# A change to a kernel

A Trainium2 kernel in raw Bass. Each change is traced through the code before it is run; then its result is given, and at the end why.

## The inputs

From the reference program:

~~~python
kernel_name = 'mk_flamingo_gated_d1_seqx_r2_7133c5'
~~~

The reference program's inputs, by name, type and shape:

~~~text
x: float32 [16, 256, 512]
ctx_1024: float32 [16, 256, 512]
g_xattn: float32 [1]
g_ffn: float32 [1]
L0_xattn_igate_kernel: float32 [1536, 8]
L0_xattn_igate_bias: float32 [8]
L0_xattn_fgate_kernel: float32 [1536, 8]
L0_xattn_fgate_bias: float32 [8]
L0_ffn_w_gate: float32 [2048, 512]
L0_ffn_w_up: float32 [2048, 512]
L0_ffn_w_down: float32 [512, 2048]
~~~

## The kernel

This version passes the check below. Parts that the changes do not touch are left out, as marked.

~~~python
from contextlib import ExitStack
import concourse.bass as bass
from concourse import mybir
F32 = mybir.dt.float32
F16 = mybir.dt.float16
BF16 = mybir.dt.bfloat16
ALU = mybir.AluOpType
ACT = mybir.ActivationFunctionType
AX_X = mybir.AxisListType.X
P = 128
MAGIC32 = 12582912.0
MAGIC16 = 1536.0
LN_EPS = 1e-5
QUANT_EPS = 1e-5
NORM_EPS = 1e-6
RMS_EPS = 1e-6
LOWEST = -3.0e38
STAT_K, RSTD_K, Q_K = 4, 2, 2
GATE_K, POST_K, LN2_K = 3, 11, 13
QUANT_K = 6
GATES, CUMSUM, A_ROWS, MAX_COLS = 0, 1, 2, 3
FULL = 4
HEAD_TILES = 2
GATE_TILES = 4
def gated_block(nc, x, ctx_t, ctx_v, small_in, w_gate, w_up, w_down, max_rows, out):
    B, S, D = x.shape
    NH = 8
    HD = D // NH
    FF = w_gate.shape[1]
    T = S // P
    KD = D // P
    KF = FF // P
    CH = 512
    NC = FF // CH
    NP = NH // 2
    VW = HD + 1
    LAST = B - 1
    assert T == 2 and KD == 4 and NC == 4 and NH == 8 and KF == 16 and B % 2 == 0
    with ExitStack() as stack:
        def sb(name, shape, dt):
            return stack.enter_context(nc.sbuf_tensor(name, shape, dt))
        def psum(name, shape, dt):
            return stack.enter_context(nc.psum_tensor(name, shape, dt))
        def sem(name):
            return stack.enter_context(nc.semaphore(name))
# ... lines 46 to 113 left out
        HW = FF + 512
# ... lines 115 to 117 left out
        hqT = stage[1][:, FF * 3:FF * 3 + FF // 2].bitcast(BF16).rearrange("p (k s) -> p k s", s=P)
# ... lines 119 to 129 left out
        abh = [ab[i][:, :].bitcast(F16) for i in range(2)]
# ... lines 131 to 149 left out
        a_full = [sem(f"a_full{i}") for i in range(2)]
        a_free = [sem(f"a_free{i}") for i in range(2)]
# ... lines 152 to 177 left out
        y_full = sem("y_full")
        o_ready = sem("o_ready")
        out_done = [sem(f"out_done{i}") for i in range(T)]
        def at(n, *batches):
            return isinstance(n, int) and n in batches
        ITER = 8
        STEPS = [(b, b + 1 if b < LAST else None, b + 2 if b + 1 < LAST else None) for b in range(B)]
        def bank_order():
            uses = [("column", 0, 0), ("column", 1, 0)] + [("score", 0, kd) for kd in range(KD)] + [("token", 0, 0)]
            for b, n, m in STEPS:
                if n is not None:
                    uses += [("score", n, kd) for kd in range(KD)]
                if m is not None:
                    uses.append(("column", m, 0))
                if b > 0:
                    uses.append(("hidden", b - 1, 1))
                uses.append(("hidden", b, 0))
                if n is not None:
                    uses.append(("token", n, 0))
            uses.append(("hidden", LAST, 1))
            return {use: k for k, use in enumerate(uses)}
        def row_order():
            uses = [("gate", m, i) for m in range(2) for i in range(4)] + [("head", 0, p) for p in range(NP)]
            for b, n, m in STEPS:
                if n is not None:
# ... lines 203 to 206 left out
        BANK, ROWS = bank_order(), row_order()
        MID = B // 2
# ... lines 209 to 212 left out
        def score_use(n, i):
            return bank_use("score", n, i)
        def hidden_use(b, t):
            return bank_use("hidden", b, t)
        def column_use(n):
            return bank_use("column", n, 0)
# ... lines 219 to 232 left out
        PW = FF * D // P // 4
        WINV, WSUM = (3, 6, 11), (1, 4, 9)
# ... lines 235 to 243 left out
        def schedule(eng, step):
            step(0, 1, 2, 0)
            with eng.Fori(0, (B - 4) // 2) as j:
                step(2 * j + 1, 2 * j + 2, 2 * j + 3, 1)
                step(2 * j + 2, 2 * j + 3, 2 * j + 4, 0)
            step(LAST - 2, LAST - 1, LAST, 1)
            step(LAST - 1, LAST, None, 0)
            step(LAST, None, None, 1)
        @block.sync
        def _(sp):
            sp.dma_start(small[:, :], small_in).then_inc(small_ready, 16)
            def keys(n, par):
                sp.dma_start(xs[par][:, :, :], x[bass.ds(n, 1), :, :].rearrange("o (t p) d -> p (o t) d", p=P)).then_inc(x_in[par], 16)
                sp.dma_start(cT[par][:, :, :], ctx_t[bass.ds(n, 1), :, :].rearrange("o (k p) s -> p (o k) s", p=P)).then_inc(ct_in[par], 16)
            def padded_values(n, par):
                sp.dma_start(values[par][:, :, :, :],
                             ctx_v[bass.ds(n, 1), :, :, :].rearrange("o (t p) h v -> p (o t) h v", p=P)).then_inc(v_in[par], 16)
            def weights(m, w, first, last):
                wv = w.rearrange("(k p) f -> p k f", p=P)
                for i in range(first, last):
                    if m == 2:
                        sp.wait_ge(w_ready[0], i + 1)
                        src = wv[:, KD * i:KD * (i + 1), :]
                    else:
                        src = wv[:, :, CH * i:CH * (i + 1)]
                    sp.dma_start(by_rows(weight_piece(m, i)), src).then_inc(w_in[m][i], 16)
            def load(n, par):
                for t in range(T):
                    sp.wait_ge(x2_ready[t], n - 1)
                keys(n, par)
                padded_values(n, par)
            def spread_max(m, par):
                sp.wait_ge(tp_free, gate_use(m, A_ROWS) + 1)
                alone(sp, sp_passed)
                sp.dma_start(max_rows[par], mrow[:, :]).then_inc(max_stored, 16)
                sp.wait_ge(max_stored, 16 * m + 16)
                alone(sp, sp_passed)
                sp.wait_ge(tp_full, FULL * (head_use(m - 1, NP - 1) + 1))
                alone(sp, sp_passed)
                sp.dma_start(dmat[:, :, 0:2, :],
                             max_rows[par:par + 1].to_broadcast([P, NH, S]).rearrange("p h (c s) -> p h c s", c=2)).then_inc(max_in, 16)
            def store(b, t):
                sp.wait_ge(o_ready, 2 * b + t + 1)
                sp.dma_start(out[bass.ds(b, 1), t * P:(t + 1) * P, :].rearrange("o p d -> p (o d)"), ot[t][:, :]).then_inc(out_done[t], 16)
            for n in range(2):
                keys(n, n)
            weights(0, w_gate, 0, 4)
            padded_values(0, 0)
            weights(1, w_up, 0, 4)
            padded_values(1, 1)
            weights(2, w_down, 0, 4)
            load(2, 0)
            def step(b, n, m, par):
                if m is not None:
                    spread_max(m, par)
                if not at(b, 0):
                    store(b - 1, 1)
                if m is not None and not at(m, LAST):
                    load(m + 1, 1 - par)
                store(b, 0)
            schedule(sp, step)
            store(LAST, 1)
            for t in range(T):
                sp.wait_ge(out_done[t], 16 * B)
        @block.gpsimd
        def _(gp):
# ... lines 310 to 326 left out
            def scale_weight(m, i):
                gp.wait_ge(winv_step, WINV[m])
                w = weight_piece(m, i)
                nc.gpsimd.tensor_scalar(w, w, winv[:, m:m + 1], MAGIC32, ALU.mult, ALU.add).then_inc(w_scaled[m], 1)
            def masks(n, p):
                gp.wait_ge(e_done, NP * n + p + 1)
                alone(gp, gp_passed)
                for e in range(2):
                    dv = dmat[:, 2 * p + e, 0:3:2, :]
                    nc.gpsimd.affine_select(out=dv, in_=dv, compare_op=ALU.is_ge, fill=0.0, base=0,
                                            pattern=[[0, 2], [1, P]], channel_multiplier=-1).then_inc(d_ready, 1)
            def residual(n, npar):
                gp.wait_ge(post_step, POST_K * n + 11)
                if not at(n, 0, 1):
                    gp.wait_ge(o_ready, 2 * n - 2)
                nc.gpsimd.tensor_tensor(x2[npar][:, 1, :], yo[:, 1, :], xs[npar][:, 1, :], ALU.add).then_inc(x2_ready[1], 1)
# ... lines 343 to 366 left out
            masks(0, 3)
            scale_weight(0, 2)
            scale_weight(0, 3)
            scale_weight(1, 0)
            residual(0, 0)
            for i in range(1, 4):
                scale_weight(1, i)
            token_factor(0, 0)
            masks(1, 0)
            masks(1, 1)
            def step(b, n, m, par):
                if n is not None:
                    masks(n, 2)
                    masks(n, 3)
                if at(b, 0):
                    scale_weight(2, 0)
                    scale_weight(2, 1)
                hidden_factor(b, 0)
                if n is not None:
                    residual(n, 1 - par)
                    token_factor(n, 1 - par)
                hidden_factor(b, 1)
                if m is not None:
                    masks(m, 0)
                    masks(m, 1)
            schedule(gp, step)
        @block.scalar
        def _(act):
            act.wait_ge(small_ready, 16)
            nc.scalar.activation(tanhs[:, :], tanhs[:, :], ACT.Tanh).then_inc(tanh_done, 1)
            nc.scalar.preload_act_table_set("natural_log_exp_and_others")
            def magnitudes(m, i, before):
                act.wait_ge(w_in[m][i], 16)
                if before:
                    act.wait_ge(asum_done[1], before)
                nc.scalar.activation(wdT[:, 0:KD, :], by_rows(weight_piece(m, i)), ACT.Abs, accum_out=asum[:, m, i:i + 1]).then_inc(asum_done[1], 1)
            def scale_weight(m, i):
                act.wait_ge(winv_step, WINV[m])
                w = weight_piece(m, i)
                nc.scalar.activation(w, w, ACT.Copy, scale=winv[:, m:m + 1], bias=MAGIC32).then_inc(w_scaled[m], 1)
            def sign_weight(m, i, scaled):
                act.wait_ge(w_scaled[m], scaled)
                nc.scalar.activation(ternary_piece(m, i), by_rows(weight_piece(m, i)), ACT.Sign,
                                     bias=minus_magic[:, :]).then_inc(w_ready[m], 1)
            def relu_square(b, t, c):
                k = 8 * b + 4 * t + c
                act.wait_ge(g_full, k + 1)
                if not (isinstance(k, int) and k < 2):
                    act.wait_ge(h_done, k - 1)
                nc.scalar.activation(relu[:, c % 2, :], gb[c % 2][:, :], ACT.Relu).then_inc(g_free, 1)
                act.wait_ge(g_free, k + 1)
                nc.scalar.activation(relu[:, c % 2, :], relu[:, c % 2, :], ACT.Square).then_inc(r2_ready, 1)
            def columns(m, dst, t):
                act.wait_ge(a_full[t], column_use(m) + 1)
                nc.scalar.activation(dst[:, :, t * P:(t + 1) * P],
                                     ab[t][:, :].rearrange("p (k s) -> p k s", s=P), ACT.Copy).then_inc(a_free[t], 1)
            def hidden_cols(b, t):
                if not (at(b, 0) and t == 0):
                    act.wait_ge(y_full, 2 * b + t)
                for e in range(2):
                    act.wait_ge(a_full[e], hidden_use(b, t) + 1)
                    nc.scalar.activation(hqT[:, e * KF // 2:(e + 1) * KF // 2, :], abh[e].rearrange("p (k s) -> p k s", s=P), ACT.Copy,
                                         bias=-MAGIC16).then_inc(a_free[e], 1)
            def quantise_high(b, t):
                act.wait_ge(quant_step, QUANT_K * (2 * b + t) + 5)
                nc.scalar.activation(hq[t][:, FF // 2:], h[t][:, FF // 2:FF], ACT.Copy, scale=hqs[:, t:t + 1],
                                     bias=MAGIC16).then_inc(hq_high, 1)
            def tokens(n, npar):
                for t in range(T):
                    act.wait_ge(a_full[t], token_use(n) + 1)
                    nc.scalar.activation(xqT[npar][:, t, :, :], abh[t][:, 0:D].rearrange("p (k s) -> p k s", s=P), ACT.Copy,
                                         bias=-MAGIC16).then_inc(a_free[t], 1)
            def exp_minus_max(n, npar):
                act.wait_ge(tp_free, gate_use(n, MAX_COLS) + 1)
                nc.scalar.activation(enm[npar][:, :, :], negm[:, :, :], ACT.Exp).then_inc(enm_ready, 1)
            def exponentials(n, p, npar):
                act.wait_ge(max_in, 16 * n + 16)
                for e in range(2):
                    hd = 2 * p + e
                    nc.scalar.activation(dmat[:, hd, 2, :], dmat[:, hd, 1, :], ACT.Exp,
                                         bias=a[npar][:, 1, hd:hd + 1], scale=-1.0).then_inc(e_low, 1)
                for e in range(2):
                    hd = 2 * p + e
                    act.wait_ge(e_low, NH * n + hd + 1)
                    dh = dmat[:, hd, 0:2, :].rearrange("p c s -> p (c s)")
                    last = nc.scalar.activation(dh, dh, ACT.Exp, bias=a[npar][:, 0, hd:hd + 1], scale=-1.0)
                last.then_inc(e_done, 1)
            def heads(n, p):
                if p == 0 and not at(n, 0):
                    act.wait_ge(ln2_step, LN2_K * n)
                act.wait_ge(tp_full, FULL * (head_use(n, p) + 1))
                nc.scalar.activation(ysb[:, :, 2 * p:2 * p + 2, :],
                                     tp[:, 0:T * 2 * VW].rearrange("p (t e v) -> p t e v", t=T, e=2),
                                     ACT.Copy).then_inc(tp_free, 1)
            def rstd_of(variances, logs, out_tile, step_sem, base):
                nc.scalar.activation(logs, variances, ACT.Ln, bias=eps_ln[:, :]).then_inc(step_sem, 1)
                act.wait_ge(step_sem, base + 1)
                nc.scalar.activation(out_tile, logs, ACT.Exp, scale=-0.5).then_inc(step_sem, 1)
            def squares(n):
                act.wait_ge(tp_free, head_use(n, NP - 1) + 1)
                for t in range(T):
                    nc.scalar.activation(ysq[:, t, :].rearrange("p (h d) -> p h d", d=HD), ysb[:, t, :, 0:HD],
                                         ACT.Square).then_inc(sq_ready, 1)
            def head_rms(n):
                act.wait_ge(post_step, POST_K * n + 8)
                nc.scalar.activation(lz[:, :, :], zz2[:, :, :], ACT.Ln, bias=eps_rms[:, :]).then_inc(rms_step, 1)
                act.wait_ge(rms_step, 2 * n + 1)
                nc.scalar.activation(rz[:, :, :], lz[:, :, :], ACT.Exp, scale=-0.5).then_inc(rms_step, 1)
            def attention_rstd(m):
                act.wait_ge(stat_step, STAT_K * m + 4)
                rstd_of(mv[:, :, 1], lnv[:, :], rstd[:, :], rstd_step, RSTD_K * m)
            def tokens_rstd(n):
                act.wait_ge(ln2_step, LN2_K * n + 4)
                rstd_of(mv2[:, :, 1], lnv2[:, :], rstd2[:, :], ln2_act, 2 * n)
            def quantise_second(n):
                act.wait_ge(ln2_step, LN2_K * n + 12)
                nc.scalar.activation(xq[:, 1, :], xm[:, 1, :], ACT.Copy, scale=qs[:, 1:2], bias=MAGIC16).then_inc(xq_ready, 1)
            def forget_gate(m):
                act.wait_ge(gate_step, GATE_K * m + 1)
                nc.scalar.activation(eabs[:, :, :], nabs[:, :, :], ACT.Exp).then_inc(gate_act, 1)
                act.wait_ge(gate_act, 2 * m + 1)
                nc.scalar.activation(lpe[:, :, :], eabs[:, :, :], ACT.Ln, bias=1.0).then_inc(gate_act, 1)
            def store_max(m):
                act.wait_ge(tp_free, gate_use(m, A_ROWS) + 1)
                act.dma_start(max_rows[m], mrow[:, :]).then_inc(max_stored, 16)
            def spread_max(m):
                act.wait_ge(max_stored, 16 * m + 16)
                if m == 1:
                    act.wait_ge(tp_full, FULL * (head_use(0, NP - 1) + 1))
                act.dma_start(dmat[:, :, 0:2, :],
                              max_rows[m:m + 1].to_broadcast([P, NH, S]).rearrange("p h (c s) -> p h c s", c=2)).then_inc(max_in, 16)
# ... lines 498 to 523 left out
            sign_weight(0, 0, 1)
            head_rms(0)
            sign_weight(0, 1, 2)
            tokens_rstd(0)
            quantise_second(0)
            sign_weight(0, 2, 3)
            tokens(0, 0)
            sign_weight(0, 3, 4)
            exponentials(1, 0, 1)
            exponentials(1, 1, 1)
            def step(b, n, m, par):
                npar = 1 - par
                prev = not at(b, 0)
                third = at(b, 0)
                if n is not None:
                    exponentials(n, 2, npar)
                    exponentials(n, 3, npar)
                relu_square(b, 0, 0)
                if n is not None:
                    heads(n, 0)
                if third:
                    magnitudes(2, 0, 4)
                relu_square(b, 0, 1)
                if m is not None:
                    attention_rstd(m)
                if n is not None:
                    heads(n, 1)
                if third:
                    magnitudes(2, 1, 5)
                relu_square(b, 0, 2)
                if n is not None:
                    heads(n, 2)
                    heads(n, 3)
                if m is not None:
                    for t in range(T):
                        columns(m, qT[par], t)
                relu_square(b, 0, 3)
                if n is not None:
                    squares(n)
                if prev:
                    hidden_cols(b - 1, 1)
                if third:
                    magnitudes(2, 2, 6)
                    magnitudes(2, 3, 7)
                if m is not None:
                    forget_gate(m)
                if n is not None:
                    head_rms(n)
                quantise_high(b, 0)
                relu_square(b, 1, 0)
                if third:
                    scale_weight(2, 2)
                    scale_weight(2, 3)
                    sign_weight(2, 0, 4)
                relu_square(b, 1, 1)
                if n is not None:
                    tokens_rstd(n)
                hidden_cols(b, 0)
                if third:
                    sign_weight(2, 1, 4)
                relu_square(b, 1, 2)
                if n is not None:
                    quantise_second(n)
                if m is not None:
                    exp_minus_max(m, par)
                if third:
                    sign_weight(2, 2, 4)
                    sign_weight(2, 3, 4)
                relu_square(b, 1, 3)
                if m is not None:
                    exponentials(m, 0, par)
                quantise_high(b, 1)
                if n is not None:
                    tokens(n, npar)
                if m is not None:
                    exponentials(m, 1, par)
            schedule(act, step)
            hidden_cols(LAST, 1)
        @block.vector
        def _(dve):
            def weight_scale(m):
                base = WINV[m] - 3
                dve.wait_ge(total_done, m + 1)
                nc.vector.tensor_reduce(wmean[:, m:m + 1], yb[:, 0:4], axis=AX_X, op=ALU.add).then_inc(winv_step, 1)
                dve.wait_ge(winv_step, base + 1)
                nc.vector.tensor_scalar(wmean[:, m:m + 1], wmean[:, m:m + 1], 1.0 / (FF * D), QUANT_EPS,
                                        ALU.mult, ALU.max).then_inc(winv_step, 1)
                dve.wait_ge(winv_step, base + 2)
                nc.vector.reciprocal(winv[:, m:m + 1], wmean[:, m:m + 1]).then_inc(winv_step, 1)
            def magnitudes(m, i):
                dve.wait_ge(w_in[m][i], 16)
                nc.vector.tensor_reduce(asum[:, m, i:i + 1], weight_piece(m, i), axis=AX_X, op=ALU.add,
                                        apply_absolute_value=True).then_inc(asum_done[0], 1)
            def round_weight(i):
                dve.wait_ge(w_scaled[1], i + 1)
                nc.vector.tensor_scalar(ternary_piece(1, i), by_rows(weight_piece(1, i)), MAGIC32, -1.0,
                                        ALU.subtract, ALU.max).then_inc(w_low, 1)
                dve.wait_ge(w_low, i + 1)
                nc.vector.tensor_scalar(ternary_piece(1, i), ternary_piece(1, i), 1.0, None, ALU.min).then_inc(w_ready[1], 1)
            def hidden(b, t, c):
                k = 8 * b + 4 * t + c
                dve.wait_ge(r2_ready, k + 1)
                dve.wait_ge(u_full, k + 1)
                nc.vector.tensor_tensor(h[t][:, c * CH:(c + 1) * CH], relu[:, c % 2, :], ub[c % 2][:, :],
                                        ALU.mult).then_inc(h_done, 1)
            def hidden_max(b, t, part):
                if part == 0:
                    dve.wait_ge(h_done, 8 * b + 4 * t + 3)
                    nc.vector.tensor_reduce(h[t][:, FF:FF + 1], h[t][:, 0:3 * CH], axis=AX_X, op=ALU.max,
                                            apply_absolute_value=True).then_inc(quant_step, 1)
                else:
                    dve.wait_ge(h_done, 8 * b + 4 * t + 4)
                    dve.wait_ge(quant_step, QUANT_K * (2 * b + t) + 1)
                    nc.vector.tensor_reduce(hmax[:, t:t + 1], h[t][:, 3 * CH:FF + 1], axis=AX_X, op=ALU.max,
                                            apply_absolute_value=True).then_inc(quant_step, 1)
            def hidden_scale(b, t, par):
                k = QUANT_K * (2 * b + t) + 2
                if t == 0:
                    dve.wait_ge(c3_ready, b + 1)
                dve.wait_ge(quant_step, k)
                if not (at(b, 0) and t == 0):
                    dve.wait_ge(dq_ready, 2 * b + t)
                nc.vector.tensor_scalar(hm1[:, t:t + 1], hmax[:, t:t + 1], c3[par][:, t:t + 1], QUANT_EPS,
                                        ALU.mult, ALU.max).then_inc(quant_step, 1)
                dve.wait_ge(quant_step, k + 1)
                nc.vector.reciprocal(rhm[:, t:t + 1], hm1[:, t:t + 1]).then_inc(quant_step, 1)
                dve.wait_ge(quant_step, k + 2)
                nc.vector.tensor_scalar(hqs[:, t:t + 1], rhm[:, t:t + 1], c3[par][:, t:t + 1], 127.0,
                                        ALU.mult, ALU.mult).then_inc(quant_step, 1)
            def quantise_low(b, t):
                dve.wait_ge(quant_step, QUANT_K * (2 * b + t) + 5)
                nc.vector.tensor_scalar(hq[t][:, 0:FF // 2], h[t][:, 0:FF // 2], hqs[:, t:t + 1], MAGIC16,
                                        ALU.mult, ALU.add).then_inc(quant_step, 1)
            def output(b, t, xpar):
                k = 2 * b + t
                dve.wait_ge(y_full, k + 1)
                dve.wait_ge(dq_ready, k + 1)
                if not at(b, 0):
                    dve.wait_ge(out_done[t], 16 * b)
                nc.vector.scalar_tensor_tensor(ot[t][:, :], yb[:, :], dq[:, t:t + 1], x2[xpar][:, t, :],
                                               ALU.mult, ALU.add).then_inc(o_ready, 1)
            def attention_stats(m, par):
                dve.wait_ge(x_in[par], loads_of(m, par))
                for t in range(T):
                    nc.vector.bn_stats(st[:, t, :], xs[par][:, t, :]).then_inc(stat_step, 1)
                for t in range(T):
                    dve.wait_ge(stat_step, STAT_K * m + 1 + t)
                    alone(dve, dve_passed)
                    nc.vector.bn_aggr(mv[:, t, :], st[:, t, :]).then_inc(stat_step, 1)
            def attention_norm(m, par):
                dve.wait_ge(rstd_step, RSTD_K * (m + 1))
                dve.wait_ge(stat_step, STAT_K * (m + 1))
                for t in range(T):
                    nc.vector.tensor_scalar(q[:, t, :], xs[par][:, t, :], mv[:, t, 0:1], rstd[:, t:t + 1],
                                            ALU.subtract, ALU.mult).then_inc(q_ready, 1)
            def gates_in(m):
                dve.wait_ge(tp_full, FULL * (gate_use(m, GATES) + 1))
                nc.vector.tensor_tensor(gates[:, :, :], tp[:, 0:T * 2 * NH].rearrange("p (t g) -> p t g", t=T),
                                        gbias[:, :, :], ALU.add).then_inc(tp_free, 1)
                dve.wait_ge(tp_free, gate_use(m, GATES) + 1)
                nc.vector.scalar_tensor_tensor(nabs[:, :, :], gates[:, :, NH:], -1.0, gates[:, :, NH:],
                                               ALU.mult, ALU.min).then_inc(gate_step, 1)
            def log_forget(m):
                dve.wait_ge(gate_act, 2 * m + 2)
                nc.vector.scalar_tensor_tensor(logf[:, :, :], gates[:, :, NH:], 0.0, lpe[:, :, :],
                                               ALU.min, ALU.subtract).then_inc(gate_step, 1)
            def cumulative(m, par):
                dve.wait_ge(tp_full, FULL * (gate_use(m, CUMSUM) + 1))
                cs = tp[:, 0:T * NH].rearrange("p (t g) -> p t g", t=T)
                nc.vector.tensor_copy(csum[:, :, :], cs).then_inc(gate_step, 1)
                nc.vector.tensor_tensor(a[par][:, :, :], gates[:, :, 0:NH], cs, ALU.subtract).then_inc(tp_free, 1)
            def running_max(m, par):
                dve.wait_ge(tp_full, FULL * (gate_use(m, A_ROWS) + 1))
                nc.vector.tensor_tensor_scan(mrow[:, :], tp[0:NH, 0:S], zeros8[:, :], LOWEST,
                                             ALU.max, ALU.add).then_inc(tp_free, 1)
            def negated_max(m):
                dve.wait_ge(tp_full, FULL * (gate_use(m, MAX_COLS) + 1))
                dve.wait_ge(gate_step, GATE_K * (m + 1))
                nc.vector.scalar_tensor_tensor(negm[:, :, :], tp[:, 0:T * NH].rearrange("p (t g) -> p t g", t=T),
                                               -1.0, csum[:, :, :], ALU.mult, ALU.subtract).then_inc(tp_free, 1)
            def weigh(n, hd):
                dve.wait_ge(a_full[hd % 2], score_use(n, hd // 2) + 1)
                dve.wait_ge(d_ready, NH * n + hd + 1)
                dh = dmat[:, hd, :, :].rearrange("p c s -> p (c s)")
                nc.vector.scalar_tensor_tensor(dh, ab[hd % 2][:, 0:3 * P], HD ** -0.5, dh,
                                               ALU.mult, ALU.mult).then_inc(a_free[hd % 2], 1)
            def normaliser(n, npar):
                k = POST_K * n + 1
# ... lines 712 to 720 left out
                nc.vector.reciprocal(rn[:, :, :], nrm[:, :, :]).then_inc(post_step, 1)
            def head_squares(n):
                k = POST_K * n + 1
                for t in range(T):
                    dve.wait_ge(sq_ready, 2 * n + t + 1)
                    nc.vector.tensor_reduce(ssq[:, t, :], ysq[:, t, :].rearrange("p (h d) -> p h d", d=HD),
                                            axis=AX_X, op=ALU.add).then_inc(post_step, 1)
                dve.wait_ge(post_step, k + 5)
                nc.vector.scalar_tensor_tensor(zz[:, :, :], ssq[:, :, :], 1.0 / HD, rn[:, :, :],
                                               ALU.mult, ALU.mult).then_inc(post_step, 1)
                dve.wait_ge(post_step, k + 6)
                nc.vector.tensor_tensor(zz2[:, :, :], zz[:, :, :], rn[:, :, :], ALU.mult).then_inc(post_step, 1)
# ... lines 733 to 740 left out
            def residual(n, npar):
                dve.wait_ge(post_step, POST_K * n + 10)
                if not at(n, 0, 1):
                    dve.wait_ge(o_ready, 2 * n - 3)
                nc.vector.tensor_tensor(x2[npar][:, 0, :], yo[:, 0, :], xs[npar][:, 0, :], ALU.add).then_inc(x2_ready[0], 1)
            def token_stats(n, npar):
                k = LN2_K * n
                for t in range(T):
                    dve.wait_ge(x2_ready[t], n + 1)
                    nc.vector.bn_stats(st2[:, t, :], x2[npar][:, t, :]).then_inc(ln2_step, 1)
                for t in range(T):
                    dve.wait_ge(ln2_step, k + 1 + t)
                    alone(dve, dve_passed)
                    nc.vector.bn_aggr(mv2[:, t, :], st2[:, t, :]).then_inc(ln2_step, 1)
            def token_centres(n, npar):
                k = LN2_K * n
                for t in range(T):
                    dve.wait_ge(ln2_step, k + 3 + t)
                    nc.vector.tensor_scalar(xm[:, t, :], x2[npar][:, t, :], mv2[:, t, 0:1], None, ALU.subtract).then_inc(ln2_step, 1)
                for t in range(T):
                    dve.wait_ge(ln2_step, k + 5 + t)
                    nc.vector.tensor_reduce(amax[:, t:t + 1], xm[:, t, :], axis=AX_X, op=ALU.max,
                                            apply_absolute_value=True).then_inc(ln2_step, 1)
            def quantise_tokens(n):
# ... lines 765 to 776 left out
                dve.wait_ge(ln2_step, k + 12)
                nc.vector.tensor_scalar(xq[:, 0, :], xm[:, 0, :], qs[:, 0:1], MAGIC16, ALU.mult, ALU.add).then_inc(ln2_step, 1)
            attention_stats(0, 0)
            attention_norm(0, 0)
# ... lines 781 to 818 left out
            for i in range(4):
                round_weight(i)
            def step(b, n, m, par):
                npar = 1 - par
                prev = not at(b, 0)
                if n is not None:
                    weigh(n, 0)
                    weigh(n, 1)
                hidden(b, 0, 0)
                if n is not None:
                    weigh(n, 2)
                    weigh(n, 3)
                if m is not None:
                    attention_stats(m, par)
                hidden(b, 0, 1)
                if n is not None:
                    weigh(n, 4)
                    weigh(n, 5)
                if m is not None:
                    attention_norm(m, par)
                if n is not None:
                    weigh(n, 6)
                    weigh(n, 7)
                hidden(b, 0, 2)
                hidden_max(b, 0, 0)
                if n is not None:
                    normaliser(n, npar)
                hidden(b, 0, 3)
                if n is not None:
                    head_squares(n)
                if m is not None:
                    gates_in(m)
                hidden_max(b, 0, 1)
                if m is not None:
                    log_forget(m)
                if not prev:
                    weight_scale(2)
                    dve.wait_ge(winv_step, WINV[2])
                    nc.vector.scalar_tensor_tensor(wprod[:, 2:3], wmean[:, 2:3], 1.0 / 127.0, tanhs[:, 1:2],
                                                   ALU.mult, ALU.mult).then_inc(winv_step, 1)
                hidden_scale(b, 0, par)
                quantise_low(b, 0)
                if n is not None:
                    scale_heads(n)
                if m is not None:
                    cumulative(m, par)
                if prev:
                    output(b - 1, 1, npar)
                if n is not None:
                    residual(n, npar)
                hidden(b, 1, 0)
                if n is not None:
                    token_stats(n, npar)
                if m is not None:
                    running_max(m, par)
                if n is not None:
                    token_centres(n, npar)
                hidden(b, 1, 1)
                if n is not None:
                    quantise_tokens(n)
                hidden(b, 1, 2)
                hidden_max(b, 1, 0)
                if m is not None:
                    negated_max(m)
                hidden(b, 1, 3)
                hidden_max(b, 1, 1)
                hidden_scale(b, 1, par)
                quantise_low(b, 1)
                output(b, 0, par)
            schedule(dve, step)
            output(LAST, 1, LAST % 2)
        @block.tensor
        def _(pe):
            def weight_total(m):
                pe.wait_ge(asum_done[0], (2, 4, 4)[m])
                pe.wait_ge(asum_done[1], (2, 4, 8)[m])
                if m > 0:
                    pe.wait_ge(winv_step, WSUM[m - 1])
                nc.tensor.matmul(yb[:, 0:4], ones[:, :], asum[:, m, :], start=True, stop=True).then_inc(total_done, 1)
            def chunk(b, t, c, par, first=0, last=2):
                k = 8 * b + 4 * t + c
                if c == 0:
                    pe.wait_ge(a_free[t], token_use(b) + 1)
                for bank, w, full, free, ready in ((gb, wgT, g_full, g_free, w_ready[0]), (ub, wuT, u_full, h_done, w_ready[1]))[first:last]:
                    if at(b, 0) and t == 0:
                        pe.wait_ge(ready, c + 1)
                    if not (isinstance(k, int) and k < 2):
                        pe.wait_ge(free, k - 1)
                    for d in range(KD):
                        last = nc.tensor.matmul(bank[c % 2][:, :], xqT[par][:, t, d, :], w[:, d, c * CH:(c + 1) * CH],
                                                start=(d == 0), stop=(d == KD - 1))
                    last.then_inc(full, 1)
            def hidden_transposes(b, t):
                use = hidden_use(b, t)
                for e in range(2):
                    if e == 0:
                        pe.wait_ge(quant_step, QUANT_K * (2 * b + t + 1))
                    else:
                        pe.wait_ge(hq_high, 2 * b + t + 1)
                    pe.wait_ge(a_free[e], use)
                    for s in range(KF // 2):
                        piece = e * KF // 2 + s
                        last = nc.tensor.transpose(abh[e][:, s * P:(s + 1) * P], hq[t][:, piece * P:(piece + 1) * P], identh[:, :])
                    last.then_inc(a_full[e], 1)
            def down(b, t, first, last):
                for c in range(first, last):
                    if c == 0 and not (at(b, 0) and t == 0):
                        pe.wait_ge(o_ready, 2 * b + t)
                    if c % (KF // 2) == 0:
                        pe.wait_ge(a_free[c // (KF // 2)], hidden_use(b, t) + 1)
                    if at(b, 0) and t == 0 and c % KD == 0:
                        pe.wait_ge(w_ready[2], c // KD + 1)
                    done = nc.tensor.matmul(yb[:, :], hqT[:, c, :], wdT[:, c, :], start=(c == 0), stop=(c == KF - 1))
                    if c == KF - 1:
                        done.then_inc(y_full, 1)
            def scores(n, hd, npar):
                e, kd = hd % 2, hd // 2
                rows = slice(HD * e, HD * (e + 1))
                pe.wait_ge(a_free[e], score_use(n, kd))
                nc.tensor.matmul(ab[e][:, 0:S], cT[npar][rows, kd, 0:P], qT[npar][rows, kd, 0:S], start=True, stop=True)
                nc.tensor.matmul(ab[e][:, S:S + P], cT[npar][rows, kd, P:S], qT[npar][rows, kd, P:S], start=True, stop=True).then_inc(a_full[e], 1)
            def heads_out(n, p, npar):
                pe.wait_ge(v_in[npar], loads_of(n, npar))
                pe.wait_ge(tp_free, head_use(n, p))
                width = P // HEAD_TILES
                tiles = [slice(width * g, width * (g + 1)) for g in range(HEAD_TILES)]
                for e in range(2):
                    hd = 2 * p + e
                    pe.wait_ge(a_free[e], score_use(n, p) + 1)
                    for block, s, t, first, last in ((0, 0, 0, True, True), (1, 0, 1, True, False), (2, 1, 1, False, True)):
                        for rows in tiles:
                            done = nc.tensor.matmul(tp[rows, (2 * t + e) * VW:(2 * t + e + 1) * VW], dmat[:, hd, block, rows],
                                                    values[npar][:, s, hd, :], start=first, stop=last)
                            if e == 1 and block == 2:
                                done.then_inc(tp_full, FULL // HEAD_TILES)
            def q_columns(m, par):
                for t in range(T):
                    pe.wait_ge(q_ready, Q_K * m + t + 1)
                    pe.wait_ge(a_free[t], column_use(m))
                    for kd in range(KD):
                        last = nc.tensor.transpose(ab[t][:, kd * P:(kd + 1) * P], q[:, t, kd * P:(kd + 1) * P], ident[:, :])
                    last.then_inc(a_full[t], 1)
            def gate_products(m, par, first, last):
                for j in range(first, min(last, T * 2 * KD)):
# ... lines 963 to 994 left out
            def token_columns(n):
                for t in range(T):
                    if t == 0:
                        pe.wait_ge(ln2_step, LN2_K * n + 13)
                    else:
                        pe.wait_ge(xq_ready, n + 1)
                    pe.wait_ge(a_free[t], token_use(n))
                    for kd in range(KD):
                        last = nc.tensor.transpose(abh[t][:, kd * P:(kd + 1) * P], xq[:, t, kd * P:(kd + 1) * P], identh[:, :])
                    last.then_inc(a_full[t], 1)
            def keep_warm(count):
                for _ in range(count):
# ... lines 1007 to 1037 left out
            heads_out(0, 2, 0)
            heads_out(0, 3, 0)
            keep_warm(6)
            weight_total(1)
            keep_warm(24)
            token_columns(0)
            def step(b, n, m, par):
                npar = 1 - par
                prev = not at(b, 0)
                if n is not None:
                    scores(n, 0, npar)
                    scores(n, 1, npar)
                chunk(b, 0, 0, par)
                if n is not None:
                    scores(n, 2, npar)
                    scores(n, 3, npar)
                    heads_out(n, 0, npar)
                chunk(b, 0, 1, par)
                if n is not None:
                    scores(n, 4, npar)
                    scores(n, 5, npar)
                    heads_out(n, 1, npar)
                    scores(n, 6, npar)
                    scores(n, 7, npar)
                chunk(b, 0, 2, par)
                if n is not None:
                    heads_out(n, 2, npar)
                if m is not None:
                    q_columns(m, par)
                if n is not None:
                    heads_out(n, 3, npar)
                chunk(b, 0, 3, par)
                if prev:
                    hidden_transposes(b - 1, 1)
                else:
                    weight_total(2)
                if m is not None:
                    gate_products(m, par, 0, 2 * T * KD)
                if prev:
                    down(b - 1, 1, 0, KF)
                if m is not None:
                    cumulative_sum(m)
                chunk(b, 1, 0, par)
                if m is not None:
                    a_rows(m, par)
                chunk(b, 1, 1, par)
                hidden_transposes(b, 0)
                chunk(b, 1, 2, par)
                if m is not None:
                    max_columns(m)
                chunk(b, 1, 3, par)
                down(b, 0, 0, KF)
                if n is not None:
                    token_columns(n)
            schedule(pe, step)
            hidden_transposes(LAST, 1)
            down(LAST, 1, 0, KF)
_INS = ["x", "ctx_t", "ctx_v", "small", "w_gate", "w_up", "w_down"]
def kernel(**inputs):
    import numpy as np
    import concourse.bacc as bacc
    from concourse.bass_utils import run_bass_kernel_spmd
    nc = bacc.Bacc("TRN2", target_bir_lowering=False, num_devices=1)
    laid = {name: np.asarray(a) for name, a in inputs.items()}
    heads = laid["L0_xattn_igate_bias"].shape[0]
# ... lines 1103 to 1113 left out
    for name in _INS:
        a = np.ascontiguousarray(laid[name])
        arrays[f"in_{name}"] = a
        args.append(nc.dram_tensor(f"in_{name}", a.shape, mybir.dt.from_np(a.dtype), kind="ExternalInput").ap())
    out = nc.dram_tensor("out_0", inputs["x"].shape, F32, kind="ExternalOutput").ap()
    max_rows = nc.dram_tensor("max_rows", [2, 8, 256], F32, kind="Internal").ap()
# ... lines 1120 to 1123 left out
~~~

## The check

Each version is built for the chip and then run in the instruction-level simulator with its race detector on. The run must end, and the outputs must be finite and agree with the reference within bounds. A version can fail by a data race, a semaphore race, a deadlock, NaN or inf, wrong values, a read of memory that it has not written, or a refusal by the build. The simulator fills memory that was never written with NaN and refuses most reads of bytes that still belong to an earlier tile.

## Change 1, to the kernel above

~~~diff
--- before.py
+++ after.py
@@ -187,10 +187,10 @@
             for b, n, m in STEPS:
                 if n is not None:
                     uses += [("score", n, kd) for kd in range(KD)]
-                if m is not None:
-                    uses.append(("column", m, 0))
                 if b > 0:
                     uses.append(("hidden", b - 1, 1))
+                if m is not None:
+                    uses.append(("column", m, 0))
                 uses.append(("hidden", b, 0))
                 if n is not None:
                     uses.append(("token", n, 0))
@@ -294,10 +294,10 @@
             weights(2, w_down, 0, 4)
             load(2, 0)
             def step(b, n, m, par):
-                if m is not None:
-                    spread_max(m, par)
                 if not at(b, 0):
                     store(b - 1, 1)
+                if m is not None:
+                    spread_max(m, par)
                 if m is not None and not at(m, LAST):
                     load(m + 1, 1 - par)
                 store(b, 0)
@@ -373,9 +373,9 @@
                 scale_weight(1, i)
             token_factor(0, 0)
             masks(1, 0)
-            masks(1, 1)
             def step(b, n, m, par):
                 if n is not None:
+                    masks(n, 1)
                     masks(n, 2)
                     masks(n, 3)
                 if at(b, 0):
@@ -388,7 +388,6 @@
                 hidden_factor(b, 1)
                 if m is not None:
                     masks(m, 0)
-                    masks(m, 1)
             schedule(gp, step)
         @block.scalar
         def _(act):
@@ -423,10 +422,9 @@
             def hidden_cols(b, t):
                 if not (at(b, 0) and t == 0):
                     act.wait_ge(y_full, 2 * b + t)
-                for e in range(2):
-                    act.wait_ge(a_full[e], hidden_use(b, t) + 1)
-                    nc.scalar.activation(hqT[:, e * KF // 2:(e + 1) * KF // 2, :], abh[e].rearrange("p (k s) -> p k s", s=P), ACT.Copy,
-                                         bias=-MAGIC16).then_inc(a_free[e], 1)
+                act.wait_ge(a_full[0], hidden_use(b, t) + 1)
+                nc.scalar.activation(hqT[:, 0:KF // 2, :], abh[0].rearrange("p (k s) -> p k s", s=P), ACT.Copy,
+                                     bias=-MAGIC16).then_inc(a_free[0], 1)
             def quantise_high(b, t):
                 act.wait_ge(quant_step, QUANT_K * (2 * b + t) + 5)
                 nc.scalar.activation(hq[t][:, FF // 2:], h[t][:, FF // 2:FF], ACT.Copy, scale=hqs[:, t:t + 1],
@@ -530,74 +528,74 @@
             tokens(0, 0)
             sign_weight(0, 3, 4)
             exponentials(1, 0, 1)
-            exponentials(1, 1, 1)
             def step(b, n, m, par):
                 npar = 1 - par
                 prev = not at(b, 0)
                 third = at(b, 0)
                 if n is not None:
+                    exponentials(n, 1, npar)
+                relu_square(b, 0, 0)
+                if n is not None:
                     exponentials(n, 2, npar)
+                relu_square(b, 0, 1)
+                if n is not None:
+                    heads(n, 0)
                     exponentials(n, 3, npar)
-                relu_square(b, 0, 0)
-                if n is not None:
-                    heads(n, 0)
-                if third:
+                if prev:
+                    quantise_high(b - 1, 1)
+                else:
                     magnitudes(2, 0, 4)
-                relu_square(b, 0, 1)
                 if m is not None:
                     attention_rstd(m)
+                relu_square(b, 0, 2)
                 if n is not None:
                     heads(n, 1)
+                    exp_minus_max(n, npar)
                 if third:
                     magnitudes(2, 1, 5)
-                relu_square(b, 0, 2)
+                relu_square(b, 0, 3)
                 if n is not None:
                     heads(n, 2)
+                if prev:
+                    hidden_cols(b - 1, 1)
+                if n is not None:
                     heads(n, 3)
+                    squares(n)
                 if m is not None:
                     for t in range(T):
                         columns(m, qT[par], t)
-                relu_square(b, 0, 3)
-                if n is not None:
-                    squares(n)
-                if prev:
-                    hidden_cols(b - 1, 1)
                 if third:
                     magnitudes(2, 2, 6)
                     magnitudes(2, 3, 7)
+                quantise_high(b, 0)
+                if n is not None:
+                    head_rms(n)
                 if m is not None:
                     forget_gate(m)
-                if n is not None:
-                    head_rms(n)
-                quantise_high(b, 0)
-                relu_square(b, 1, 0)
                 if third:
                     scale_weight(2, 2)
                     scale_weight(2, 3)
                     sign_weight(2, 0, 4)
+                relu_square(b, 1, 0)
+                if third:
+                    sign_weight(2, 1, 4)
                 relu_square(b, 1, 1)
                 if n is not None:
                     tokens_rstd(n)
                 hidden_cols(b, 0)
                 if third:
-                    sign_weight(2, 1, 4)
-                relu_square(b, 1, 2)
-                if n is not None:
-                    quantise_second(n)
-                if m is not None:
-                    exp_minus_max(m, par)
-                if third:
                     sign_weight(2, 2, 4)
                     sign_weight(2, 3, 4)
+                relu_square(b, 1, 2)
+                if n is not None:
+                    quantise_second(n)
                 relu_square(b, 1, 3)
+                if n is not None:
+                    tokens(n, npar)
                 if m is not None:
                     exponentials(m, 0, par)
-                quantise_high(b, 1)
-                if n is not None:
-                    tokens(n, npar)
-                if m is not None:
-                    exponentials(m, 1, par)
             schedule(act, step)
+            quantise_high(LAST, 1)
             hidden_cols(LAST, 1)
         @block.vector
         def _(dve):
@@ -654,6 +652,12 @@
                 dve.wait_ge(quant_step, QUANT_K * (2 * b + t) + 5)
                 nc.vector.tensor_scalar(hq[t][:, 0:FF // 2], h[t][:, 0:FF // 2], hqs[:, t:t + 1], MAGIC16,
                                         ALU.mult, ALU.add).then_inc(quant_step, 1)
+            def hidden_cols(b, t):
+                dve.wait_ge(a_full[1], hidden_use(b, t) + 1)
+                if not (at(b, 0) and t == 0):
+                    dve.wait_ge(y_full, 2 * b + t)
+                nc.vector.tensor_scalar(hqT[:, KF // 2:KF, :], abh[1].rearrange("p (k s) -> p k s", s=P), MAGIC16, None,
+                                        ALU.subtract).then_inc(a_free[1], 1)
             def output(b, t, xpar):
                 k = 2 * b + t
                 dve.wait_ge(y_full, k + 1)
@@ -825,32 +829,28 @@
                     weigh(n, 0)
                     weigh(n, 1)
                 hidden(b, 0, 0)
+                if m is not None:
+                    attention_stats(m, par)
                 if n is not None:
                     weigh(n, 2)
                     weigh(n, 3)
-                if m is not None:
-                    attention_stats(m, par)
                 hidden(b, 0, 1)
+                if m is not None:
+                    attention_norm(m, par)
                 if n is not None:
                     weigh(n, 4)
                     weigh(n, 5)
-                if m is not None:
-                    attention_norm(m, par)
+                hidden(b, 0, 2)
                 if n is not None:
                     weigh(n, 6)
                     weigh(n, 7)
-                hidden(b, 0, 2)
                 hidden_max(b, 0, 0)
+                hidden(b, 0, 3)
+                if prev:
+                    hidden_cols(b - 1, 1)
+                hidden_max(b, 0, 1)
                 if n is not None:
                     normaliser(n, npar)
-                hidden(b, 0, 3)
-                if n is not None:
-                    head_squares(n)
-                if m is not None:
-                    gates_in(m)
-                hidden_max(b, 0, 1)
-                if m is not None:
-                    log_forget(m)
                 if not prev:
                     weight_scale(2)
                     dve.wait_ge(winv_step, WINV[2])
@@ -859,33 +859,41 @@
                 hidden_scale(b, 0, par)
                 quantise_low(b, 0)
                 if n is not None:
+                    head_squares(n)
+                if m is not None:
+                    gates_in(m)
+                if n is not None:
                     scale_heads(n)
                 if m is not None:
-                    cumulative(m, par)
+                    log_forget(m)
                 if prev:
                     output(b - 1, 1, npar)
+                if m is not None:
+                    cumulative(m, par)
                 if n is not None:
                     residual(n, npar)
+                if m is not None:
+                    running_max(m, par)
+                if n is not None:
+                    token_stats(n, npar)
                 hidden(b, 1, 0)
-                if n is not None:
-                    token_stats(n, npar)
-                if m is not None:
-                    running_max(m, par)
                 if n is not None:
                     token_centres(n, npar)
                 hidden(b, 1, 1)
                 if n is not None:
                     quantise_tokens(n)
+                hidden_cols(b, 0)
                 hidden(b, 1, 2)
+                if m is not None:
+                    negated_max(m)
                 hidden_max(b, 1, 0)
-                if m is not None:
-                    negated_max(m)
                 hidden(b, 1, 3)
                 hidden_max(b, 1, 1)
+                output(b, 0, par)
                 hidden_scale(b, 1, par)
                 quantise_low(b, 1)
-                output(b, 0, par)
             schedule(dve, step)
+            hidden_cols(LAST, 1)
             output(LAST, 1, LAST % 2)
         @block.tensor
         def _(pe):
@@ -1044,51 +1052,55 @@
             def step(b, n, m, par):
                 npar = 1 - par
                 prev = not at(b, 0)
+                chunk(b, 0, 0, par)
                 if n is not None:
                     scores(n, 0, npar)
                     scores(n, 1, npar)
-                chunk(b, 0, 0, par)
+                chunk(b, 0, 1, par)
                 if n is not None:
                     scores(n, 2, npar)
                     scores(n, 3, npar)
                     heads_out(n, 0, npar)
-                chunk(b, 0, 1, par)
+                chunk(b, 0, 2, par)
                 if n is not None:
                     scores(n, 4, npar)
                     scores(n, 5, npar)
                     heads_out(n, 1, npar)
                     scores(n, 6, npar)
                     scores(n, 7, npar)
-                chunk(b, 0, 2, par)
+                chunk(b, 0, 3, par)
                 if n is not None:
                     heads_out(n, 2, npar)
-                if m is not None:
-                    q_columns(m, par)
-                if n is not None:
-                    heads_out(n, 3, npar)
-                chunk(b, 0, 3, par)
                 if prev:
                     hidden_transposes(b - 1, 1)
                 else:
                     weight_total(2)
+                if n is not None:
+                    heads_out(n, 3, npar)
+                if m is not None:
+                    q_columns(m, par)
+                if prev:
+                    down(b - 1, 1, 0, KF // 2)
                 if m is not None:
                     gate_products(m, par, 0, 2 * T * KD)
                 if prev:
-                    down(b - 1, 1, 0, KF)
+                    down(b - 1, 1, KF // 2, KF)
                 if m is not None:
                     cumulative_sum(m)
-                chunk(b, 1, 0, par)
+                chunk(b, 1, 0, par, 0, 1)
                 if m is not None:
                     a_rows(m, par)
+                chunk(b, 1, 0, par, 1, 2)
                 chunk(b, 1, 1, par)
                 hidden_transposes(b, 0)
                 chunk(b, 1, 2, par)
                 if m is not None:
                     max_columns(m)
+                down(b, 0, 0, KF // 2)
                 chunk(b, 1, 3, par)
-                down(b, 0, 0, KF)
                 if n is not None:
                     token_columns(n)
+                down(b, 0, KF // 2, KF)
             schedule(pe, step)
             hidden_transposes(LAST, 1)
             down(LAST, 1, 0, KF)
~~~

### Trace

1. Hunks in order.
- `bank_order`: "hidden b-1" now precedes "column m" (banks `ab[0..1]`, `a_full`, `a_free`).
- sync: `store(b-1,1)` precedes `spread_max(m)`.
- gpsimd: `masks(.,1)` moves from the prologue and step end to the next step's start (`e_done`, `d_ready`).
- scalar `hidden_cols`: keeps only half 0 of `hqT`.
- scalar step: `exponentials(.,1)`, `exp_minus_max` and `quantise_high(.,1)` slip to the next step; `heads`, `columns`, `squares` and `magnitudes(2,.)` are reordered.
- vector: new `hidden_cols` for half 1 (`abh[1]` to `hqT`, `a_free[1]`); the step is reordered.
- tensor: `chunk(b,0,.)` now precedes the scores; `hidden_transposes`/`weight_total(2)` go before `heads_out(n,3)` and `q_columns`; `down` and one `chunk` are split.

2. Bank order. PE now visits scores, `hidden_transposes(b-1,1)`, `q_columns(m)`, `hidden_transposes(b,0)`, `token_columns(n)`. The new list reads score, hidden b-1, column, hidden b, token. The two agree, also at b=0, where there is no earlier hidden use. `bank_use` is partly left out, so its symbolic form is not examined.

3. Sync order. Does `store(b-1,1)` wait on anything behind `spread_max(m)`? It waits `o_ready` for 2b, from the vector `output(b-1,1)`. That needs `down(b-1,1,...)`, which depends on transposes and `quant_step`, not on `max_in` of m. The first reader of the spread rows is `exponentials(m,0)` at the step's end. No cycle here.

4. Masks and exponentials. At b=0, n=1, `weigh(1,0)` and `weigh(1,1)` need `d_ready` 9 and 10, from `masks(1,0)` in the prologue. `weigh(1,2)` needs 11, from `masks(1,1)`, which waits `e_done` 6. Scalar runs `exponentials(1,1)` first in the step. Pairs 2 and 3 precede `relu_square(0,0,1)` and `relu_square(0,0,2)`. The counts stay in sequence.

5. Vector `hidden_cols`. The input is an fp16 view of PSUM with 8×128 elements, the output 8×128 bf16 elements in SBUF. The Trainium skill's PSUM page allows VectorE reads of any dtype, and subtracting 1536 undoes the offset. `y_full >= 2b+t` guards the previous `down`. PE waits `a_free[1]` at `hidden_use+1` before the upper eight products. Could the scalar `quantise_high` overwrite the upper half of `hq[t]` before the e=1 transposes have read it, now that scalar's `hidden_cols` no longer waits `a_full[1]`? It waits `quant_step`, and the vector engine raises that only after its own `hidden_cols` wait on `a_full[1]`. Closed.

6. `exp_minus_max(n,npar)`. The old step covered only m from 2 up, so n=1 must have been made in the prologue. The new step makes n=1 again at b=0, an extra `enm_ready` increment. The value is the same, since `negated_max(2)` comes after `hidden(0,1,2)`, which waits on a `r2_ready` that follows the exponential on scalar. Later normalisers may find their count met early; `normaliser` is partly left out. They sit after `hidden(b,0,3)`, whose `r2_ready` wait comes from a Square issued after `exp_minus_max(n)`. The Trainium skill's PSUM page gives ScalarE a strict FIFO queue. No corruption is shown by the printed lines.

7. PE, step 0 (b=0, n=1, m=2, `prev` false), around the moved branch:
- `chunk(0,0,3)`
- `heads_out(1,2)`
- `weight_total(2)`
- `heads_out(1,3)`
- `q_columns(2)`

`weight_total(2)` executes `pe.wait_ge(asum_done[1], (2, 4, 8)[m])`, so it waits for 8.

8. Who brings `asum_done[1]` to 8? Scalar `magnitudes` ends in `.then_inc(asum_done[1], 1)`. The calls in step 0 are `magnitudes(2, 0, 4)`, `magnitudes(2, 1, 5)`, `magnitudes(2, 2, 6)` and `magnitudes(2, 3, 7)`. The third argument is the count awaited before each, so they produce 5, 6, 7 and 8. Vector `magnitudes` raises `asum_done[0]` instead. The value 8 therefore needs `magnitudes(2,3,7)`.

9. Scalar, step 0, in the new order:
- `relu_square(0,0,3)`
- `heads(1,2)`
- no hidden columns, since `prev` is false
- `heads(1,3)`
- `squares(1)`
- `columns(2, qT[0], t)` for t = 0, 1
- `magnitudes(2,2,6)`
- `magnitudes(2,3,7)`

`heads(1,3)` executes `act.wait_ge(tp_full, FULL * (head_use(n, p) + 1))`. The increments for that use come from `heads_out(1,3)`: two column tiles, each `done.then_inc(tp_full, FULL // HEAD_TILES)`.

10. Could that `tp_full` count arrive otherwise? Every earlier use in row order contributes its own 4, and the use after head 3 is the gate group, which PE issues later still. PE is stopped in `weight_total(2)` before `heads_out(1,3)`. Scalar is stopped in `heads(1,3)` with `asum_done[1]` at 6. PE needs 8. Neither can advance. A second closure of the same cycle is `columns(2,...)`: it waits `a_full` at `column_use(2)+1`, raised only by `q_columns(2)`, also behind `weight_total(2)`.

11. Comparison with the old order. PE issued `heads_out(n,3)` and `q_columns` before `weight_total(2)`, and scalar likewise had `heads(n,3)` and `columns` before the last two magnitudes. PE's wait then came after everything scalar needed. The diff moves the `else: weight_total(2)` branch together with `hidden_transposes(b-1,1)`, ahead of both, while `magnitudes(2,2,6)` and `magnitudes(2,3,7)` stay behind them. Timing cannot alter this: both are in-stream waits.

12. Remaining places. For prev steps, `hidden_transposes(b-1,1)` needs `hq_high` 2b, from `quantise_high(b-1,1)` after `relu_square(b,0,1)`, and `weigh(n,6)`/`weigh(n,7)` before `hidden(b,0,3)`; both are reachable. `output(b,0)` waits for `down(b,0,8,16)` behind `token_columns(n)`, whose inputs `ln2_step` 13 and `xq_ready` are raised earlier by vector and scalar. No second cycle. `gate_products` and `cumulative_sum` are partly left out, and they do not enter the cycle at b=0.

13. Weighing. The doubled `enm_ready` increment is at most a weakness and is covered by another order. The step 0 cycle is certain on every schedule: PE in `weight_total(2)` for `asum_done[1] >= 8`, scalar in `heads(1,3)` for `tp_full` of head 3. The forecast is a deadlock in the first step.

Verdict before the run: it deadlocks (chance of passing: 3 in 100).

### Result

The version deadlocked.

~~~text
DeadlockException: Deadlock detected!
simulate(): machine quiescent with 12 timeline(s) still parked — deadlock:
  Core 0: ACT waits for PE, PE waits for ACT.
  The program has branches, so an instruction said to be still to come may never run.
  Core 0: ACT is stuck at I-777 (Activation, kernel.py:456): tp_full (Sem138) is 60 and must be >= 64. PE I-3441 (Matmult, kernel.py:958) would add 2, but comes 13 instructions after I-3425, where PE is stuck; 61 more instructions would add to it.
  Core 0: PE is stuck at I-3425 (EventSemaphore, just before kernel.py:905): asum_done1 (Sem115) is 6 and must be >= 8. ACT I-787 (Activation, kernel.py:401) would add 1, but comes 6 instructions after I-777, where ACT is stuck; 1 more instruction would add to it.
  Core 0: PL is stuck at I-327 (TensorScalarPtr, kernel.py:330): winv_step (Sem117) is 8 and must be >= 11. DV
~~~

## Trying a fix

Steps 7 to 10 found it. PE at I-3425 is `weight_total(2)`, with `asum_done1` at 6 of 8. ACT at I-777 is `heads(1, 3)`, with `tp_full` at 60 of 64. Moving only `weight_total(2)` behind `heads_out` and `q_columns` keeps the earlier `hidden_transposes`.

~~~diff
--- before.py
+++ after.py
@@ -1074,6 +1074,4 @@
                 if prev:
                     hidden_transposes(b - 1, 1)
-                else:
-                    weight_total(2)
                 if n is not None:
                     heads_out(n, 3, npar)
@@ -1082,4 +1080,6 @@
                 if prev:
                     down(b - 1, 1, 0, KF // 2)
+                else:
+                    weight_total(2)
                 if m is not None:
                     gate_products(m, par, 0, 2 * T * KD)
~~~

PE issues everything that `heads(1, 3)` and `columns(2, ...)` await before it waits for 8, and scalar then reaches `magnitudes(2, 3, 7)` before any wait on `weight_scale(2)`. No count changes. The risk is a second fault so far unreached: the extra `enm_ready` increment, the left-out `normaliser`, or `hqT` now split between two engines. The printed orders cover these, so a pass is likelier. Chance of passing: 79 in 100.

The patched version passed the check.

The pass confirms that the step 0 cycle is gone and that no second fault showed behind it; the patched version was not run on a chip. The try said that the printed orders cover the remaining risks; for `normaliser`, whose lines are partly left out, they cover only its place in the vector step, and the pass, not the printed code, speaks for the rest. The patch cures the fault: `weight_total(2)` again follows `heads_out(n, 3, npar)` and `q_columns`. It gives up only that block's earlier place. Moving the last two `magnitudes` ahead of scalar's `heads(n, 3)` is another place to mend.

## Why change 1 failed

The deciding rule comes from the code and the message: a wait can be met only by increments that do not sit behind it. Before the change, PE issued `heads_out(n, 3, npar)` and `q_columns` ahead of `weight_total(2)`, so scalar could pass its own waits and reach the last `magnitudes`. The Trainium skill's debugging page lists unsatisfiable semaphore waits as a cause of hangs, so a chip would hang as well (not run).

The trace in hindsight. The trace reached the real cause; steps 7 to 10 decided it. Step 6 rested on left-out lines: the prologue call and the extra `enm_ready` increment are inferred, and `normaliser` is partly unseen. Step 10's claim about use order leans on `row_order`, and the message fits it. The doubled `exp_minus_max` of step 6, if it exists, also stands in the patched version; that pass shows the checker accepts it. The pass also shows that the reorderings cleared in steps 2 to 5 and 12 hold together in the simulator, though none was tested alone.

To carry over. When a block that waits, such as `weight_total(2)`, is moved earlier on one engine, list every increment its wait needs and follow the waits that stand ahead of each of those increments, through further engines if need be. None of those waits may need an increment that now comes after the moved block.
